# A change to a kernel

A Trainium2 kernel in raw Bass. Each change is traced through the code before it is run; then its result is given, and at the end why.

## The inputs

From the reference program:

~~~python
kernel_name = 'mk_xattn_ffn_d4_seqx_r8_f9d2dc'
~~~

The reference program's inputs, by name, type and shape:

~~~text
x: float32 [16, 128, 256]
ctx_2048: float32 [16, 128, 256]
fside_S2_0: float32 [128]
mask_SxS2_bc0: bool [128, 128]
mask_BxS2_bk0: bool [16, 128]
L0_xattn_Wq: float32 [256, 256]
L0_xattn_bq: float32 [256]
L0_xattn_Wk: float32 [64, 256]
L0_xattn_bk: float32 [64]
L0_xattn_Wv: float32 [64, 256]
L0_xattn_bv: float32 [64]
L0_xattn_Wo: float32 [256, 256]
L0_xattn_bo: float32 [256]
L0_ffn_w_gate: float32 [1024, 256]
L0_ffn_w_up: float32 [1024, 256]
L0_ffn_w_down: float32 [256, 1024]
L1_xattn_k: float32 [16, 256]
L1_ffn_w_norm: float32 [256]
L1_ffn_w_router: float32 [256, 32]
L1_ffn_w_gate: float32 [32, 256, 176]
L1_ffn_w_up: float32 [32, 256, 176]
L1_ffn_w_down: float32 [32, 176, 256]
L1_ffn_sw_gate: float32 [256, 704]
L1_ffn_sw_up: float32 [256, 704]
L1_ffn_sw_down: float32 [704, 256]
L1_ffn_w_shared_gate: float32 [256, 1]
L2_xattn_Wq: float32 [256, 256]
L2_xattn_Wk: float32 [64, 256]
L2_xattn_Wv: float32 [64, 256]
L2_xattn_Wfc: float32 [256, 256]
L2_xattn_bfc: float32 [256]
L2_ffn_Wr: float32 [16, 256]
L2_ffn_bias: float32 [16]
L2_ffn_Wg: float32 [16, 256, 128]
L2_ffn_Wu: float32 [16, 256, 128]
L2_ffn_Wd: float32 [16, 128, 256]
L2_ffn_sWg: float32 [256, 128]
L2_ffn_sWu: float32 [256, 128]
L2_ffn_sWd: float32 [128, 256]
L3_ffn_gate_kernel: float32 [256, 8]
L3_ffn_wi_0: float32 [8, 256, 256]
L3_ffn_wi_1: float32 [8, 256, 256]
L3_ffn_wo: float32 [8, 256, 256]
~~~

## The kernel

This version passes the check below. Parts that the changes do not touch are left out, as marked.

~~~python
from contextlib import ExitStack, contextmanager
import numpy as np
import concourse.bass as bass
from concourse import mybir
P = 128
B = 16
T = B * P
D = 256
KC = D // P
H, HD = 32, 8
G = 8
R = H // G
# ... lines 13 to 53 left out
def after(t, n):
    return not isinstance(t, int) or t >= n
def ahead(t, n, total=B):
    return not isinstance(t, int) or t + n < total
EPS_Q = float(np.float32(1e-5))
FF = 1024
# ... lines 60 to 64 left out
class Core:
    def __init__(self, nc, ctx, dram):
# ... lines 67 to 85 left out
        self.identb = self.sb("identb", [P, P], BF16)
        self.head_of_row = self.sb("head_of_row", [P, R])
# ... lines 88 to 91 left out
        self.ctxT = self.sb("ctxT_all", [P, KC, B, P], F32, self.early)
# ... lines 93 to 129 left out
def load_inputs(core):
    nc, dram = core.nc, core.dram
    with core.stage() as st:
        const = core.sem("load_const", st)
        x_in = [core.sem(f"x_in{n}", st) for n in range(B // X_PART)]
        band = core.sb("load_band", [P, 4, R], F32, st)
# ... lines 136 to 143 left out
        def _(pool):
            pool.memset(core.minus_half[:, :], -0.5).then_inc(const, 1)
            pool.memset(core.ident[:, :], 0.0).then_inc(const, 1)
            pool.memset(core.identb[:, :], 0.0).then_inc(const, 1)
            pool.wait_ge(const, 3)
            for m in (core.ident, core.identb):
# ... lines 150 to 153 left out
            pool.affine_select(out=band[:, :, :].rearrange("p g r -> p (g r)"), in_=band[:, :, :].rearrange("p g r -> p (g r)"), compare_op=ALU.is_ge, fill=0.0, base=0,
                               pattern=[[-HD, P // HD]], channel_multiplier=1).then_inc(const, 1)
            pool.wait_ge(const, 7)
            pool.affine_select(out=band[:, :, :].rearrange("p g r -> p (g r)"), in_=band[:, :, :].rearrange("p g r -> p (g r)"), compare_op=ALU.is_ge, fill=0.0, base=HD - 1,
                               pattern=[[HD, P // HD]], channel_multiplier=-1).then_inc(const, 1)
        @block.vector
        def _(dve):
# ... lines 161 to 164 left out
            dve.tensor_copy(core.same_block[:, :].rearrange("p (h i) -> p h i", i=HD),
                            band[:, :, :].rearrange("p g r -> p (g r)").unsqueeze(2).broadcast_to([P, P // HD, HD]))
            dve.drain()
            for rows, width in ((core.head_of_row, HD), (core.odd_head_of_row, 16)):
# ... lines 169 to 174 left out
def load_ahead(core, sp):
    for n, key in enumerate(("l0f_wg", "l0f_wu", "l0f_wd")):
        sp.dma_start(core.ffn_raw[n][:, :], core.dram[key]).then_inc(core.ffn_in[n], 16)
    sp.dma_start(core.had[:, :], core.dram["had"]).then_inc(core.had_in, 16)
    for c in range(KC):
        sp.dma_start(core.ctxT[:, c, :, :], core.dram["ctxT"][:, :, c, :].rearrange("b p t -> p b t"))\
# ... lines 181 to 183 left out
def hold_experts(core, name, ctx):
    E, FE = EXPERTS[name]
    FCH = min(FE, P)
    core.experts[name] = (core.sb(f"{name}_w_gu_all", [P, E * KC * 2 * FE], F32, ctx),
                          core.sb(f"{name}_w_d_all", [FCH, E * (FE // FCH) * D], F32, ctx))
def load_experts(core, sp, name):
    w_gu_all, w_d_all = core.experts[name]
    E = EXPERTS[name][0]
# ... lines 192 to 194 left out
def gqa_attention(core, name, w, masked):
    nc, dram = core.nc, core.dram
    with core.stage() as st:
# ... lines 198 to 201 left out
        wq, wk, wo = (sb(n, [P, KC, D]) for n in ("wq", "wk", "wo"))
        wv = sb("wv", [P, KC, G * HD])
        bias_o = sb("bias_o", [P, D])
        if masked:
            bias_q, bias_k = sb("bias_q", [P, KC]), sb("bias_k", [P, KC])
            bias_v = sb("bias_v", [P, G * HD])
            pad_u8, pair_u8 = sb("pad_u8", [P, T], U8), sb("pair_u8", [P, P], U8)
            pad_neg, pair_neg = sb("pad_neg", [P, T], BF16), sb("pair_neg", [P, P], BF16)
            mask = [sb(f"mask{u}", [P, P], BF16) for u in range(2)]
        ctxT = [sb(f"ctxT{u}", [P, KC, P]) for u in range(2)]
        xn = sb("xn", [P, D])
        xnT = sb("xnT", [P, KC, P])
        qT, kT = [sb(f"qT{u}", [P, KC, P]) for u in range(2)], sb("kT", [P, KC, P])
        k_head = [sb(f"k_head{u}", [P, KC, R, P]) for u in range(2)]
        v_aug = [sb(f"v_aug{u}", [P, G, 32]) for u in range(2)]
        neg_max = sb("neg_max", [P, 4, R])
        prob = [sb(f"prob{s}", [P, W4]) for s in range(8)]
        probT = [sb(f"probT{s}", [P, W4]) for s in range(8)]
        o_sb = [sb(f"o_sb{c}", [P, W4]) for c in range(2)]
        recip = sb("recip", [P, R, 4])
        attn = [sb(f"attn{u}", [P, D]) for u in range(2)]
        attnT = sb("attnT", [P, KC, P])
        y_sb = sb("y_sb", [P, D])
        ps_s = [core.ps(f"{name}_ps_s{s}", [P, W4], F32, st) for s in range(4)]
# ... lines 226 to 236 stand in the diff
        rstd_done = sem("rstd_done")
        block = st.enter_context(nc.Block())
        @block.sync
        def _(sp):
            def load_ctx(b, u):
                sp.dma_start(ctxT[u][:, :, :], dram["ctxT"][bass.ds(b, 1)].rearrange("a p c t -> p (a c) t"))\
                  .then_inc(ctx_in[u], 16)
            load_ctx(0, 0)
            for buf, key in ((wq, "wq"), (wk, "wk"), (wv, "wv"), (wo, "wo")):
                sp.dma_start(buf[:, :, :], dram[w[key]]).then_inc(w_in, 16)
            sp.dma_start(bias_o[:, :], dram[w["bo"]].partition_broadcast(P)).then_inc(w_in, 16)
            if masked:
                sp.dma_start(bias_q[:, :], dram[w["bq"]]).then_inc(w_in, 16)
                sp.dma_start(bias_k[:, :], dram[w["bk"]]).then_inc(w_in, 16)
                sp.dma_start(bias_v[:, :], dram[w["bv"]].partition_broadcast(P)).then_inc(w_in, 16)
                sp.dma_start(pair_u8[:, :], dram["pair_mask"]).then_inc(w_in, 16)
                sp.dma_start(pad_u8[:, :], dram["pad_mask"].partition_broadcast(P)).then_inc(w_in, 16)
            load_ctx(1, 1)
            if masked:
# ... lines 256 to 262 stand in the diff
        @block.gpsimd
        def _(pool):
            all_rstd(pool, core, rstd_done)
            for u in range(2):
                pool.memset(v_aug[u][:, :, :], 0.0).then_inc(const_done, 1)
            pool.wait_ge(const_done, 2)
            for u in range(2):
                pool.memset(v_aug[u][:, :, HD], 1.0).then_inc(const_done, 1)
            if masked:
                pool.wait_ge(w_in, 16 * n_loads)
                pool.tensor_scalar(pair_neg[:, :], pair_u8[:, :], NEG, 1.0, ALU.mult, ALU.mult)
                pool.tensor_scalar(pad_neg[:, :], pad_u8[:, :], NEG, 1.0, ALU.mult, ALU.mult)
                pool.drain()
            def spread(b, u):
                if after(b, 2):
                    pool.wait_ge(s_put, b * G - G)
# ... lines 279 to 285 stand in the diff
                                       core.head_of_row[:, :].unsqueeze(2).broadcast_to([P, R, P]), ALU.mult)\
                        .then_inc(k_spread, 1)
            over_tiles(pool, spread)
        @block.vector
        def _(dve):
            def xn_of(b):
                if after(b, 1):
# ... lines 293 to 300 stand in the diff
                    dve.tensor_tensor(v_aug[u][:, :, 0:HD], psv, bias_v[:, :].rearrange("p (g d) -> p g d", g=G),
                                      ALU.add).then_inc(v_done, 1)
                else:
                    dve.tensor_copy(v_aug[u][:, :, 0:HD], psv).then_inc(v_done, 1)
            def find_max(b, c, j):
                n = b * G + 4 * c + j
                dve.wait_ge(s_put, n + 1)
                dve.tensor_reduce(neg_max[:, j, :], ps_s[j][:, :].rearrange("p (r k) -> p r k", r=R),
                                  AX.X, ALU.max, negate=True).then_inc(max_done, 1)
            def copy_probT(b, c, j):
                n = b * G + 4 * c + j
                dve.wait_ge(t_put, n + 1)
                if after(b, 1) and j == 0:
                    dve.wait_ge(pv_put, b * 2 + c - 1)
                dve.tensor_copy(probT[4 * c + j][:, :], ps_t[j % 2][:, :]).then_inc(t_done, 1)
            def weigh(b, u, c):
                dve.wait_ge(r_put, b * 2 + c + 1)
                o = ps_o[:, :].rearrange("p (r g e) -> p r g e", r=R, g=4)
                dve.reciprocal(recip[:, :, :], o[:, :, :, HD])
                dve.drain()
                if c == 0 and after(b, 2):
                    dve.wait_ge(a_put, b - 1)
                dve.tensor_tensor(attn[u][:, c * P:c * P + P].rearrange("p (g r d) -> p r g d", g=4, r=R),
                                  o[:, :, :, 0:HD], recip[:, :, :].unsqueeze(3).broadcast_to([P, R, 4, HD]),
                                  ALU.mult).then_inc(attn_done, 1)
            def add_to_x(b):
                dve.wait_ge(y_put, b + 1)
                dve.tensor_tensor(y_sb[:, :], ps_io[:, D:2 * D], bias_o[:, :], ALU.add).then_inc(y_read, 1)
                dve.drain()
# ... lines 330 to 365 stand in the diff
        def _(act):
# ... lines 367 to 389 stand in the diff
                if after(b, 1):
                    act.wait_ge(t_put, n - 7)
                for r in range(R):
                    last = act.activation(prob[4 * c + j][:, r * P:r * P + P], ps_s[j][:, r * P:r * P + P], ACT.Exp,
                                          bias=neg_max[:, j, r:r + 1])
                last.then_inc(exp_done, 1)
            def copy_o(b, c):
                act.wait_ge(pv_put, b * 2 + c + 1)
# ... lines 398 to 431 stand in the diff
                pe.wait_ge(xn_done, b + 1)
# ... lines 433 to 466 stand in the diff
                        pe.wait_ge(exp_done, b * G + 4 * c + j - 3)
                    pe.matmul(ps_s[j][:, :], qT[u][rows, c, :], k_head[u][rows, c, :, :].rearrange("p r k -> p (r k)"),
                              start=not masked, stop=True).then_inc(s_put, 1)
            def turn_prob(b, c, j):
                n = b * G + 4 * c + j
                pe.wait_ge(exp_done, n + 1)
                if c or j >= 2 or after(b, 1):
                    pe.wait_ge(t_done, n - 1)
                for r in range(R):
                    last = pe.transpose(ps_t[j % 2][:, r * P:r * P + P], prob[4 * c + j][:, r * P:r * P + P],
                                        core.ident[:, :])
                last.then_inc(t_put, 1)
            def weigh_values(b, c, u):
                pe.wait_ge(t_done, b * G + 4 * c + 4)
                if c == 0:
                    pe.wait_ge(v_done, b + 1)
                if c or after(b, 1):
                    pe.wait_ge(attn_done, b * 2 + c)
                for j in range(4):
                    last = pe.matmul(ps_o[32 * j:32 * j + 32, :], v_aug[u][:, 4 * c + j, :], probT[4 * c + j][:, :],
                                     start=True, stop=True)
                last.then_inc(pv_put, 1)
            def turn_o(b, c):
                pe.wait_ge(o_done, b * 2 + c + 1)
                for r in range(R):
                    last = pe.transpose(ps_o[:, r * P:r * P + P], o_sb[c][:, r * P:r * P + P], core.ident[:, :])
# ... lines 493 to 502 stand in the diff
            def project_out(b):
                pe.wait_ge(a_done, b + 1)
                for c in range(KC):
# ... lines 506 to 545 stand in the diff
            project_out(B - 1)
def channel_attention(core, name):
    nc, dram = core.nc, core.dram
    CH, CD = 8, 16
    with core.stage() as st:
        def sb(n, shape, dt=F32):
            return core.sb(f"{name}_{n}", shape, dt, st)
        def sem(n):
            return core.sem(f"{name}_{n}", st)
        ctxT = [sb(f"ctxT{u}", [P, KC, P]) for u in range(2)]
        ctx = [sb(f"ctx{u}", [P, D]) for u in range(2)]
        xn = [sb(f"xn{u}", [P, D]) for u in range(2)]
        q_head = [sb(f"q_head{u}", [P, 2, D]) for u in range(2)]
        v_aug = [sb(f"v_aug{u}", [P, KC, CH, 32]) for u in range(2)]
        neg_max = sb("neg_max", [P, 4, 2])
        prob = [sb(f"prob{s}", [P, W4]) for s in range(8)]
        probT = [sb(f"probT{s}", [P, W4]) for s in range(8)]
        o_sb = [sb(f"o_sb{c}", [P, D]) for c in range(2)]
        recip = sb("recip", [P, 2, 4])
        attn = [sb(f"attn{u}", [P, 2, P]) for u in range(2)]
        ps_s = [core.ps(f"{name}_ps_s{s}", [P, W4], F32, st) for s in range(4)]
# ... lines 567 to 569 left out
        (const_done, xn_done, q_spread, v_done, s_put, max_done, exp_done, t_put, t_done_v, t_done_a, pv_put, o_done,
         r_put, attn_done, a_put, x_done) = (sem(n) for n in (
             "const_done", "xn_done", "q_spread", "v_done", "s_put", "max_done", "exp_done", "t_put",
             "t_done_v", "t_done_a", "pv_put", "o_done", "r_put", "attn_done", "a_put", "x_done"))
        ctx_in = [sem(f"ctx_in{u}") for u in range(2)]
        rstd_done = sem("rstd_done")
        block = st.enter_context(nc.Block())
        def ctx_loaded(eng, b, u):
            eng.wait_ge(ctx_in[u], (b - u) * 16 + 32)
        @block.sync
        def _(sp):
            def load_ctx(b, u):
                sp.dma_start(ctxT[u][:, :, :], dram["ctxT"][bass.ds(b, 1)].rearrange("a p c t -> p (a c) t"))\
                  .then_inc(ctx_in[u], 16)
                sp.dma_start(ctx[u][:, :], dram["ctx"][bass.ds(b, 1)].rearrange("a p d -> p (a d)"))\
                  .then_inc(ctx_in[u], 16)
            load_ctx(0, 0)
            load_ctx(1, 1)
            with sp.Fori(0, (B - 2) // 2) as i:
                for u in range(2):
                    sp.wait_ge(s_put, i * (2 * CH) + (u + 1) * CH)
                    sp.wait_ge(v_done, i * 2 + u + 1)
# ... lines 592 to 594 left out
        def _(pool):
            all_rstd(pool, core, rstd_done)
            for u in range(2):
                pool.memset(v_aug[u][:, :, :, :], 0.0).then_inc(const_done, 1)
            pool.wait_ge(const_done, 2)
            for u in range(2):
                pool.memset(v_aug[u][:, :, :, CD], 1.0).then_inc(const_done, 1)
            def spread(b, u):
                pool.wait_ge(xn_done, b + 1)
                if after(b, 2):
                    pool.wait_ge(s_put, b * CH - CH)
                pool.tensor_tensor(q_head[u][:, :, :], xn[u][:, :].unsqueeze(1).broadcast_to([P, 2, D]),
                                   core.odd_head_of_row[:, :].unsqueeze(2).broadcast_to([P, 2, D]), ALU.mult)\
# ... lines 608 to 610 left out
        def _(dve):
            def xn_of(b, u):
                if after(b, 2):
                    dve.wait_ge(q_spread, b - 1)
                normalise(dve, core, xn[u][:, :], b).then_inc(xn_done, 1)
            def find_max(b, c, j):
                dve.wait_ge(s_put, b * CH + 4 * c + j + 1)
                dve.tensor_reduce(neg_max[:, j, :], ps_s[j][:, :].rearrange("p (r k) -> p r k", r=2),
                                  AX.X, ALU.max, negate=True).then_inc(max_done, 1)
            def copy_probT(b, c, j):
                dve.wait_ge(t_put, b * CH + 4 * c + j + 1)
                if after(b, 1):
                    dve.wait_ge(pv_put, b * 2 + c - 1)
                dve.tensor_copy(probT[4 * c + j][:, :], ps_t[j % 2][:, :]).then_inc(t_done_v, 1)
            def weigh(b, u, c):
                dve.wait_ge(r_put, b * 2 + c + 1)
                o = ps_o[:, :].rearrange("p (m h e) -> p m h e", m=2, h=4)
                dve.reciprocal(recip[:, :, :], o[:, :, :, CD])
                dve.drain()
                if c == 0 and after(b, 2):
                    dve.wait_ge(a_put, b - 1)
                out = attn[u][:, :, :].rearrange("p m (h two d) -> p m h two d", two=2, d=CD)
                dve.tensor_tensor(out[:, :, :, c, :], o[:, :, :, 0:CD],
                                  recip[:, :, :].unsqueeze(3).broadcast_to([P, 2, 4, CD]), ALU.mult).then_inc(attn_done, 1)
            def add_to_x(b):
                dve.wait_ge(a_put, b + 1)
                dve.tensor_tensor(core.xt(b), core.xt(b), ps_out[:, :], ALU.add).then_inc(x_done, 1)
                dve.drain()
                row_stats(dve, core, b)
            def batch(b, u):
                for c in range(2):
                    if c == 0 and ahead(b, 1):
                        xn_of(b + 1, 1 - u)
                    find_max(b, c, 0)
                    find_max(b, c, 1)
                    before = (b, 0) if c else (b - 1, 1)
                    if c or after(b, 1):
                        copy_probT(*before, 1)
                    find_max(b, c, 2)
                    find_max(b, c, 3)
                    if c == 0 and after(b, 2):
                        add_to_x(b - 2)
                    if c or after(b, 1):
                        copy_probT(*before, 3)
                    if after(b, 1):
                        weigh(b - 1, 1 - u, c)
            dve.wait_ge(rstd_done, 1)
            xn_of(0, 0)
            over_tiles(dve, batch)
            copy_probT(B - 1, 1, 1)
            copy_probT(B - 1, 1, 3)
            weigh(B - 1, 1, 0)
            add_to_x(B - 2)
            weigh(B - 1, 1, 1)
            add_to_x(B - 1)
            finish_stats(dve, core)
        @block.scalar
        def _(act):
            def values(b, u):
                ctx_loaded(act, b, u)
                if after(b, 2):
                    act.wait_ge(pv_put, b * 2 - 2)
                act.activation(v_aug[u][:, :, :, 0:CD], ctxT[u][:, :, :].rearrange("p c (h d) -> p c h d", h=CH),
                               ACT.Copy).then_inc(v_done, 1)
            def exps(b, c, j):
                n = b * CH + 4 * c + j
                act.wait_ge(max_done, n + 1)
                if after(b, 1):
                    act.wait_ge(t_put, n - 7)
                for m in range(2):
                    last = act.activation(prob[4 * c + j][:, m * D:m * D + D], ps_s[j][:, m * D:m * D + D], ACT.Exp,
                                          bias=neg_max[:, j, m:m + 1])
                last.then_inc(exp_done, 1)
            def copy_probT(b, c, j):
                act.wait_ge(t_put, b * CH + 4 * c + j + 1)
                if after(b, 1):
                    act.wait_ge(pv_put, b * 2 + c - 1)
                act.activation(probT[4 * c + j][:, :], ps_t[j % 2][:, :], ACT.Copy).then_inc(t_done_a, 1)
            def copy_o(b, c):
                act.wait_ge(pv_put, b * 2 + c + 1)
                if after(b, 1):
                    act.wait_ge(r_put, b * 2 + c - 1)
                act.activation(o_sb[c][:, :], ps_o[:, :], ACT.Copy).then_inc(o_done, 1)
            def batch(b, u):
                for c in range(2):
                    before = (b, 0) if c else (b - 1, 1)
                    exps(b, c, 0)
                    if c or after(b, 1):
                        copy_probT(*before, 0)
                    exps(b, c, 1)
                    exps(b, c, 2)
                    if c or after(b, 1):
                        copy_probT(*before, 2)
                    exps(b, c, 3)
                    if after(b, 1):
                        copy_o(b - 1, c)
                    if c == 1 and ahead(b, 1):
                        values(b + 1, 1 - u)
            act.wait_ge(const_done, 4)
# ... lines 710 to 716 left out
        def _(pe):
            def scores(b, c, u):
                if c == 0:
                    ctx_loaded(pe, b, u)
                    pe.wait_ge(q_spread, b + 1)
                for m in range(2):
                    for j in range(4):
                        rows = slice(32 * j, 32 * j + 32)
                        if m == 0 and (c or after(b, 1)):
                            pe.wait_ge(exp_done, b * CH + 4 * c + j - 3)
                        mm = pe.matmul(ps_s[j][:, m * D:m * D + D], q_head[u][rows, c, m * P:m * P + P], ctx[u][rows, :],
                                       start=True, stop=True)
                        if m:
                            mm.then_inc(s_put, 1)
            def turn_prob(b, c, j):
                n = b * CH + 4 * c + j
                pe.wait_ge(exp_done, n + 1)
                if c or j >= 2 or after(b, 1):
                    pe.wait_ge((t_done_a, t_done_v)[j % 2], b * 4 + 2 * c + j // 2)
                for m in range(2):
                    for k in range(2):
                        last = pe.transpose(ps_t[j % 2][:, k * D + m * P:k * D + m * P + P],
                                            prob[4 * c + j][:, m * D + k * P:m * D + k * P + P], core.ident[:, :])
                last.then_inc(t_put, 1)
            def weigh_values(b, c, u):
                pe.wait_ge(t_done_a, b * 4 + 2 * c + 2)
                pe.wait_ge(t_done_v, b * 4 + 2 * c + 2)
                if c == 0:
                    pe.wait_ge(v_done, b + 1)
                if c or after(b, 1):
                    pe.wait_ge(attn_done, b * 2 + c)
                for k in range(2):
                    for j in range(4):
                        last = pe.matmul(ps_o[32 * j:32 * j + 32, :], v_aug[u][:, k, 2 * j + c, :],
                                         probT[4 * c + j][:, k * D:k * D + D], start=(k == 0), stop=(k == 1))
                last.then_inc(pv_put, 1)
            def turn_o(b, c):
                pe.wait_ge(o_done, b * 2 + c + 1)
                for m in range(2):
                    last = pe.transpose(ps_o[:, m * P:m * P + P], o_sb[c][:, m * P:m * P + P], core.ident[:, :])
                last.then_inc(r_put, 1)
            def turn_attn(b, u):
                pe.wait_ge(attn_done, b * 2 + 2)
                if after(b, 1):
                    pe.wait_ge(x_done, b)
                for m in range(2):
                    last = pe.transpose(ps_out[:, m * P:m * P + P], attn[u][:, m, :], core.ident[:, :])
                last.then_inc(a_put, 1)
            def batch(b, u):
                for c in range(2):
# ... lines 767 to 769 left out
                    before = (b, 0) if c else (b - 1, 1)
# ... lines 771 to 790 left out
def hadamard_ffn(core, name):
    nc, dram = core.nc, core.dram
    with core.stage() as st:
# ... lines 794 to 798 left out
        wq = [sb(f"w_int{n}", [P, KC * FF], BF16) for n in range(3)]
# ... lines 800 to 828 left out
        (const_done, sum_done, mean_put, scale_done, w_rounded, w_done, xq_done, deq_done, xqT_put, xqT_done, gate_put,
         up_put, silu_done, prod_done, mixed_done, mixT_put, mixT_done, had_put, b_scale, round_done, hq_done,
         hqT_put, hqT_done, y_put, x_done) = (sem(n) for n in (
# ... lines 832 to 837 left out
        def _(pool):
            all_rstd(pool, core, rstd_done)
            pool.memset(ones[:, :], 1.0).then_inc(const_done, 1)
            pool.memset(magic[:, :], MAGIC).then_inc(const_done, 1)
# ... lines 842 to 854 left out
        def _(dve):
# ... lines 856 to 864 left out
            def clip_weights():
                for n in range(3):
# ... lines 867 to 869 left out
                    dve.tensor_scalar(wq[n][:, :], raw[n][:, :], MAGIC, None, ALU.subtract).then_inc(w_done, 1)
# ... lines 871 to 909 left out
            def add_to_x(t, u):
                dve.wait_ge(y_put, t + 1)
                dve.scalar_tensor_tensor(out=core.xt(t), in0=ps_y, scalar=b_deq[u][:, :], in1=core.xt(t),
                                         op0=ALU.mult, op1=ALU.add).then_inc(x_done, 1)
                dve.drain()
                row_stats(dve, core, t)
# ... lines 916 to 936 left out
        def _(act):
            def copy_xqT(t, u):
# ... lines 939 to 941 left out
                act.activation(xqT[u][:, :, :].rearrange("p c t -> p (c t)"), ps_xqT, ACT.Copy).then_inc(xqT_done, 1)
# ... lines 943 to 948 left out
            def copy_mixedT(t, half):
# ... lines 950 to 952 left out
                act.activation(mixedT[:, half * W4:half * W4 + W4], ps_t[:, :], ACT.Copy).then_inc(mixT_done, 1)
# ... lines 954 to 1077 left out
def gated_long_conv(core, name):
# ... lines 1079 to 1081 left out
    with core.stage() as st:
# ... lines 1083 to 1086 left out
        ctxT, taps = core.ctxT, core.taps
# ... lines 1088 to 1093 left out
        ctx_in = [sem(f"ctx_in{r}") for r in range(RING)]
# ... lines 1095 to 1241 left out
def moe_ffn(core, name, E, K, FE, capacity=None, shared=0, rms=False, biased=False, renorm=False, top_softmax=False,
# ... lines 1243 to 1250 left out
    with core.stage() as st:
# ... lines 1252 to 1266 left out
        before, onesb = sb("before", [P, P], BF16), sb("onesb", [P, P], BF16)
# ... lines 1268 to 1296 left out
        if biased:
            bias = sb("bias", [P, E])
# ... lines 1299 to 1888 left out
STAGES = {
# ... lines 1890 to 1895 left out
    "L0A": lambda core: gqa_attention(core, "l0a", dict(
        wq="l0a_wq", wk="l0a_wk", wv="l0a_wv", wo="l0a_wo", bq="l0a_bq", bk="l0a_bk", bv="l0a_bv", bo="l0a_bo"), True),
    "L2A": lambda core: gqa_attention(core, "l2a", dict(
        wq="l2a_wq", wk="l2a_wk", wv="l2a_wv", wo="l2a_wo", bo="l2a_bo"), False),
# ... lines 1900 to 1903 left out
        core = Core(nc, ctx, dram)
        core.out = out
# ... lines 1906 to 1980 left out
~~~

## The check

Each version is built for the chip and then run in the instruction-level simulator with its race detector on. The run must end, and the outputs must be finite and agree with the reference within bounds. A version can fail by a data race, a semaphore race, a deadlock, NaN or inf, wrong values, a read of memory that it has not written, or a refusal by the build. The simulator fills memory that was never written with NaN and refuses most reads of bytes that still belong to an earlier tile.

## Change 1, to the kernel above

~~~diff
--- before.py
+++ after.py
@@ -226,11 +226,11 @@
         ps_t = [core.ps(f"{name}_ps_t{s}", [P, W4], F32, st) for s in range(2)]
         ps_o = core.ps(f"{name}_ps_o", [P, W4], F32, st)
         ps_io = core.ps(f"{name}_ps_io", [P, W4], F32, st)
-        (w_in, const_done, mask_done, xn_done, xnT_put, xnT_done, qk_put, qk_done,
-         k_spread, v_put, v_done, s_put, max_done, exp_done, t_put, t_done, pv_put, o_done, r_put, attn_done,
+        (w_in, const_done, mask_done, xn_done, xnT_put, xnT_done, q_put, q_done, kv_put, k_done,
+         k_spread, v_done, s_put, max_done, exp_done, t_put, t_done, pv_put, o_done, r_put, attn_done,
          a_put, a_done, y_put, y_read) = (sem(n) for n in (
-             "w_in", "const_done", "mask_done", "xn_done", "xnT_put", "xnT_done", "qk_put",
-             "qk_done", "k_spread", "v_put", "v_done", "s_put", "max_done", "exp_done", "t_put", "t_done",
+             "w_in", "const_done", "mask_done", "xn_done", "xnT_put", "xnT_done", "q_put", "q_done",
+             "kv_put", "k_done", "k_spread", "v_done", "s_put", "max_done", "exp_done", "t_put", "t_done",
              "pv_put", "o_done", "r_put", "attn_done", "a_put", "a_done", "y_put", "y_read"))
         ctx_in = [sem(f"ctx_in{u}") for u in range(2)]
         n_loads = 10 if masked else 5
@@ -256,7 +256,7 @@
                 load_ahead(core, sp)
             with sp.Fori(0, (B - 2) // 2) as i:
                 for u in range(2):
-                    sp.wait_ge(v_put, i * 2 + u + 1)
+                    sp.wait_ge(kv_put, i * 2 + u + 1)
                     load_ctx(i * 2 + u + 2, u)
             if not masked:
                 load_experts(core, sp, "l2f")
@@ -279,7 +279,7 @@
                 if masked:
                     pool.tensor_tensor(mask[u][:, :], pair_neg[:, :], pad_neg[:, bass.ds(b * P, P)], ALU.add)\
                         .then_inc(mask_done, 1)
-                pool.wait_ge(qk_done, b * 4 + 4)
+                pool.wait_ge(k_done, b * 2 + 2)
                 for c in range(KC):
                     pool.tensor_tensor(k_head[u][:, c, :, :],
                                        kT[:, c:c + 1, :].broadcast_to([P, R, P]),
@@ -293,8 +293,8 @@
                     dve.wait_ge(xnT_put, b)
                 normalise(dve, core, xn[:, :], b).then_inc(xn_done, 1)
             def values(b, u):
-                dve.wait_ge(v_put, b + 1)
-                psv = ps_io[:, 0:G * HD].rearrange("p (g d) -> p g d", g=G)
+                dve.wait_ge(kv_put, b + 1)
+                psv = ps_io[:, D:D + G * HD].rearrange("p (g d) -> p g d", g=G)
                 if after(b, 2):
                     dve.wait_ge(pv_put, b * 2 - 2)
                 if masked:
@@ -330,36 +330,50 @@
                 dve.tensor_tensor(core.xt(b), core.xt(b), y_sb[:, :], ALU.add)
                 dve.drain()
                 row_stats(dve, core, b)
+            def copy_attnT(b):
+                dve.wait_ge(a_put, b + 1)
+                if after(b, 1):
+                    dve.wait_ge(y_put, b)
+                dve.tensor_copy(attnT[:, :, :].rearrange("p c t -> p (c t)"), ps_io[:, 0:D]).then_inc(a_done, 1)
             def batch(b, u):
-                for c in range(2):
-                    if c == 0 and ahead(b, 1):
-                        xn_of(b + 1)
-                    for j in range(4):
-                        find_max(b, c, j)
-                    before = (b, 0) if c else (b - 1, 1)
-                    if c or after(b, 1):
-                        copy_probT(*before, 0)
-                        copy_probT(*before, 1)
-                    if c == 0 and after(b, 2):
-                        add_to_x(b - 2)
-                    if c or after(b, 1):
-                        copy_probT(*before, 2)
-                        copy_probT(*before, 3)
-                    if c == 1 and ahead(b, 1):
-                        values(b + 1, 1 - u)
-                    if after(b, 1):
-                        weigh(b - 1, 1 - u, c)
+                if after(b, 2):
+                    weigh(b - 2, u, 1)
+                if ahead(b, 1):
+                    xn_of(b + 1)
+                for j in range(4):
+                    find_max(b, 0, j)
+                if ahead(b, 1):
+                    values(b + 1, 1 - u)
+                if after(b, 1):
+                    copy_probT(b - 1, 1, 0)
+                    copy_probT(b - 1, 1, 1)
+                if after(b, 2):
+                    copy_attnT(b - 2)
+                if after(b, 1):
+                    copy_probT(b - 1, 1, 2)
+                    copy_probT(b - 1, 1, 3)
+                if after(b, 2):
+                    add_to_x(b - 2)
+                if after(b, 1):
+                    weigh(b - 1, 1 - u, 0)
+                for j in range(4):
+                    find_max(b, 1, j)
+                for j in range(4):
+                    copy_probT(b, 0, j)
             dve.wait_ge(rstd_done, 1)
             xn_of(0)
             dve.wait_ge(w_in, 16 * n_loads)
             dve.wait_ge(const_done, 4)
             values(0, 0)
             over_tiles(dve, batch)
+            weigh(B - 2, 0, 1)
             for j in range(4):
                 copy_probT(B - 1, 1, j)
+            copy_attnT(B - 2)
+            add_to_x(B - 2)
             weigh(B - 1, 1, 0)
-            add_to_x(B - 2)
             weigh(B - 1, 1, 1)
+            copy_attnT(B - 1)
             add_to_x(B - 1)
             finish_stats(dve, core)
         @block.scalar
@@ -367,23 +381,29 @@
             def copy_xnT(b):
                 act.wait_ge(xnT_put, b + 1)
                 if after(b, 1):
-                    act.wait_ge(qk_put, b)
+                    act.wait_ge(q_put, b)
                 act.activation(xnT[:, :, :].rearrange("p c t -> p (c t)"), ps_io[:, 0:D], ACT.Copy)\
                     .then_inc(xnT_done, 1)
-            def copy_qk(b, u):
-                act.wait_ge(qk_put, b + 1)
+            def copy_k(b):
+                act.wait_ge(kv_put, b + 1)
                 if after(b, 1):
                     act.wait_ge(k_spread, b * 2)
+                for c in range(KC):
+                    if masked:
+                        act.activation(kT[:, c, :], ps_io[:, c * P:c * P + P], ACT.Identity, bias=bias_k[:, c:c + 1])\
+                            .then_inc(k_done, 1)
+                    else:
+                        act.activation(kT[:, c, :], ps_io[:, c * P:c * P + P], ACT.Copy).then_inc(k_done, 1)
+            def copy_q(b, u):
+                act.wait_ge(q_put, b + 1)
                 if after(b, 2):
                     act.wait_ge(s_put, b * G - G)
-                for n, (to, bias) in enumerate(((kT, "k"), (qT[u], "q"))):
-                    for c in range(KC):
-                        src = ps_io[:, (KC - KC * n + c) * P:(KC - KC * n + c + 1) * P]
-                        if masked:
-                            act.activation(to[:, c, :], src, ACT.Identity,
-                                           bias=(bias_q if bias == "q" else bias_k)[:, c:c + 1]).then_inc(qk_done, 1)
-                        else:
-                            act.activation(to[:, c, :], src, ACT.Copy).then_inc(qk_done, 1)
+                for c in range(KC):
+                    src = ps_io[:, D + c * P:D + c * P + P]
+                    if masked:
+                        act.activation(qT[u][:, c, :], src, ACT.Identity, bias=bias_q[:, c:c + 1]).then_inc(q_done, 1)
+                    else:
+                        act.activation(qT[u][:, c, :], src, ACT.Copy).then_inc(q_done, 1)
             def exps(b, c, j):
                 n = b * G + 4 * c + j
                 act.wait_ge(max_done, n + 1)
@@ -398,34 +418,32 @@
                 if after(b, 1):
                     act.wait_ge(r_put, b * 2 + c - 1)
                 act.activation(o_sb[c][:, :], ps_o[:, :], ACT.Copy).then_inc(o_done, 1)
-            def copy_attnT(b):
-                act.wait_ge(a_put, b + 1)
+            def batch(b, u):
+                exps(b, 0, 0)
+                exps(b, 0, 1)
+                if ahead(b, 1):
+                    copy_k(b + 1)
+                exps(b, 0, 2)
+                exps(b, 0, 3)
                 if after(b, 1):
-                    act.wait_ge(y_put, b)
-                act.activation(attnT[:, :, :].rearrange("p c t -> p (c t)"), ps_io[:, 0:D], ACT.Copy)\
-                    .then_inc(a_done, 1)
-            def batch(b, u):
-                for c in range(2):
-                    exps(b, c, 0)
-                    exps(b, c, 1)
-                    if c == 1 and ahead(b, 1):
-                        copy_qk(b + 1, 1 - u)
-                    if c == 0 and after(b, 2):
-                        copy_attnT(b - 2)
-                    exps(b, c, 2)
-                    exps(b, c, 3)
-                    if after(b, 1):
-                        copy_o(b - 1, c)
-                    if c == 0 and ahead(b, 1):
-                        copy_xnT(b + 1)
+                    copy_o(b - 1, 0)
+                exps(b, 1, 0)
+                exps(b, 1, 1)
+                if ahead(b, 1):
+                    copy_xnT(b + 1)
+                exps(b, 1, 2)
+                exps(b, 1, 3)
+                if ahead(b, 1):
+                    copy_q(b + 1, 1 - u)
+                if after(b, 1):
+                    copy_o(b - 1, 1)
             copy_xnT(0)
             act.wait_ge(w_in, 16 * n_loads)
-            copy_qk(0, 0)
+            copy_q(0, 0)
+            copy_k(0)
             over_tiles(act, batch)
             copy_o(B - 1, 0)
-            copy_attnT(B - 2)
             copy_o(B - 1, 1)
-            copy_attnT(B - 1)
         @block.tensor
         def _(pe):
             def turn_xn(b):
@@ -433,34 +451,41 @@
                 if after(b, 3):
                     pe.wait_ge(y_read, b - 2)
                 elif b:
-                    pe.wait_ge(v_done, b)
+                    pe.wait_ge(k_done, b * 2 + 2)
+                    pe.wait_ge(v_done, b + 1)
                 for c in range(KC):
                     last = pe.transpose(ps_io[:, c * P:c * P + P], xn[:, c * P:c * P + P], core.ident[:, :])
                 last.then_inc(xnT_put, 1)
-            def project_qk(b, u):
+            def project_q(b):
                 pe.wait_ge(xnT_done, b + 1)
+                for m in range(KC):
+                    for c in range(KC):
+                        last = pe.matmul(ps_io[:, D + m * P:D + m * P + P], wq[:, c, m * P:m * P + P], xnT[:, c, :],
+                                         start=(c == 0), stop=(c == KC - 1))
+                last.then_inc(q_put, 1)
+            def project_kv(b, u):
                 pe.wait_ge(ctx_in[u], (b - u) * 8 + 16)
-                for n, (wt, src) in enumerate(((wq, xnT), (wk, ctxT[u]))):
-                    for m in range(KC):
-                        for c in range(KC):
-                            last = pe.matmul(ps_io[:, (n * KC + m) * P:(n * KC + m + 1) * P],
-                                             wt[:, c, m * P:m * P + P], src[:, c, :], start=(c == 0), stop=(c == KC - 1))
-                last.then_inc(qk_put, 1)
-            def project_v(b, u):
-                pe.wait_ge(qk_done, b * 4 + 4)
+                pe.wait_ge(q_done, b * 2 if after(b, 1) else 2)
+                for m in range(KC):
+                    for c in range(KC):
+                        pe.matmul(ps_io[:, m * P:m * P + P], wk[:, c, m * P:m * P + P], ctxT[u][:, c, :],
+                                  start=(c == 0), stop=(c == KC - 1))
                 for c in range(KC):
-                    last = pe.matmul(ps_io[:, 0:G * HD], ctxT[u][:, c, :], wv[:, c, :], start=(c == 0), stop=(c == KC - 1))
-                last.then_inc(v_put, 1)
+                    last = pe.matmul(ps_io[:, D:D + G * HD], ctxT[u][:, c, :], wv[:, c, :], start=(c == 0), stop=(c == KC - 1))
+                last.then_inc(kv_put, 1)
+            def masks(b, c, u):
+                if not masked:
+                    return
+                if c == 0:
+                    pe.wait_ge(mask_done, b + 1)
+                for j in range(4):
+                    if c or after(b, 1):
+                        pe.wait_ge(exp_done, b * G + 4 * c + j - 3)
+                    pe.matmul(ps_s[j][:, :].rearrange("p (r k) -> p r k", r=R), core.identb[:, :],
+                              mask[u][:, :].unsqueeze(1).broadcast_to([P, R, P]), start=True, stop=False)
             def scores(b, c, u):
-                if masked:
-                    if c == 0:
-                        pe.wait_ge(mask_done, b + 1)
-                    for j in range(4):
-                        if c or after(b, 1):
-                            pe.wait_ge(exp_done, b * G + 4 * c + j - 3)
-                        pe.matmul(ps_s[j][:, :].rearrange("p (r k) -> p r k", r=R), core.identb[:, :],
-                                  mask[u][:, :].unsqueeze(1).broadcast_to([P, R, P]), start=True, stop=False)
                 pe.wait_ge(k_spread, b * 2 + c + 1)
+                pe.wait_ge(q_done, b * 2 + c + 1)
                 for j in range(4):
                     rows = slice(32 * j, 32 * j + 32)
                     if not masked and (c or after(b, 1)):
@@ -493,10 +518,11 @@
                 last.then_inc(r_put, 1)
             def turn_attn(b, u):
                 pe.wait_ge(attn_done, b * 2 + 2)
-                if not ahead(b, 2):
+                if ahead(b, 3):
+                    pe.wait_ge(k_done, b * 2 + 8)
+                    pe.wait_ge(v_done, b + 4)
+                elif b == B - 1:
                     pe.wait_ge(y_read, b)
-                else:
-                    pe.wait_ge(v_done, b + 3)
                 for c in range(KC):
                     last = pe.transpose(ps_io[:, c * P:c * P + P], attn[u][:, c * P:c * P + P], core.ident[:, :])
                 last.then_inc(a_put, 1)
@@ -506,40 +532,49 @@
                     last = pe.matmul(ps_io[:, D:2 * D], attnT[:, c, :], wo[:, c, :], start=(c == 0), stop=(c == KC - 1))
                 last.then_inc(y_put, 1)
             def batch(b, u):
-                for c in range(2):
-                    scores(b, c, u)
-                    if c == 0 and after(b, 2):
-                        turn_attn(b - 2, u)
-                    if c == 1 and ahead(b, 1):
-                        project_qk(b + 1, 1 - u)
-                    before = (b, 0) if c else (b - 1, 1)
-                    if c or after(b, 1):
-                        turn_prob(*before, 0)
-                        turn_prob(*before, 1)
-                    if after(b, 1):
-                        weigh_values(b - 1, c, 1 - u)
-                    if c == 0 and after(b, 2):
-                        project_out(b - 2)
-                    if c == 1 and ahead(b, 1):
-                        project_v(b + 1, 1 - u)
-                    if c or after(b, 1):
-                        turn_prob(*before, 2)
-                        turn_prob(*before, 3)
-                    if c == 0 and ahead(b, 1):
-                        turn_xn(b + 1)
-                    if after(b, 1):
-                        turn_o(b - 1, c)
+                masks(b, 0, u)
+                if after(b, 2):
+                    turn_o(b - 2, 1)
+                scores(b, 0, u)
+                if ahead(b, 1):
+                    project_kv(b + 1, 1 - u)
+                if after(b, 1):
+                    turn_prob(b - 1, 1, 0)
+                    turn_prob(b - 1, 1, 1)
+                    weigh_values(b - 1, 0, 1 - u)
+                if after(b, 2):
+                    turn_attn(b - 2, u)
+                if after(b, 1):
+                    turn_prob(b - 1, 1, 2)
+                    turn_prob(b - 1, 1, 3)
+                if after(b, 2):
+                    project_out(b - 2)
+                masks(b, 1, u)
+                if after(b, 1):
+                    turn_o(b - 1, 0)
+                scores(b, 1, u)
+                if ahead(b, 1):
+                    turn_xn(b + 1)
+                turn_prob(b, 0, 0)
+                turn_prob(b, 0, 1)
+                if after(b, 1):
+                    weigh_values(b - 1, 1, 1 - u)
+                if ahead(b, 1):
+                    project_q(b + 1)
+                turn_prob(b, 0, 2)
+                turn_prob(b, 0, 3)
             turn_xn(0)
             pe.wait_ge(w_in, 16 * n_loads)
-            project_qk(0, 0)
-            project_v(0, 0)
+            project_q(0)
+            project_kv(0, 0)
             over_tiles(pe, batch)
+            turn_o(B - 2, 1)
             for j in range(4):
                 turn_prob(B - 1, 1, j)
             weigh_values(B - 1, 0, 1)
-            turn_o(B - 1, 0)
             turn_attn(B - 2, 0)
             project_out(B - 2)
+            turn_o(B - 1, 0)
             weigh_values(B - 1, 1, 1)
             turn_o(B - 1, 1)
             turn_attn(B - 1, 1)
~~~

### Trace

1. Hunks in order.
- Semaphores: `qk_put`, `qk_done` and `v_put` go; `q_put`, `q_done`, `kv_put` and `k_done` come.
- `sync` reloads `ctxT[u]` on `kv_put`.
- Pool `spread` waits `k_done >= b*2+2`.
- DVE `values` waits `kv_put` and reads `ps_io[:, D:D+64]`.
- DVE gains `copy_attnT`; `batch` and the tail are reordered, with `values(b+1)` ahead of `copy_probT(b-1, 1, *)` and `weigh(b-2, u, 1)` first.
- ACT splits `copy_qk` into `copy_k` and `copy_q`, loses `copy_attnT`, and `batch` is reordered.
- PE `turn_xn`: new waits. `project_qk` and `project_v` become `project_q` and `project_kv`; `masks` is split from `scores`.
- PE `turn_attn`: new waits. PE `batch` and tail are reordered, with `weigh_values(b-1, 1)` near the end of the tile.

2. Names and counts. `q_done` and `k_done` rise by 2 a tile; `kv_put`, `q_put` and `v_done` by 1. `project_kv(b)` waits `q_done >= b*2 if after(b, 1) else 2`. Is this one tile short? `project_kv(b+1)` is issued early in tile b, before `project_q(b+1)`, so the last Q in `ps_io` is tile b's, whose copy brings `q_done` to 2(b+1), the awaited value. In the prologue, `project_q(0)` then `project_kv(0)` wait 2. The count is right.

3. `sync`: `load_ctx(i*2+u+2, u)` waits `kv_put >= i*2+u+1`. Both projections that read `ctxT[u]` come before the `last.then_inc(kv_put, 1)`, so the reload is safe. `scores` waits `q_done >= b*2+c+1`, which matches the `qT[u][rows, c, :]` it reads.

4. `ps_io` is 512 fp32 columns, one 2 KiB bank. Who reads it after `project_kv`? `copy_k` on ACT reads columns 0–255 after `act.wait_ge(kv_put, b + 1)`, and `values` on DVE reads 256–319 after `dve.wait_ge(kv_put, b + 1)`. No wait orders the two. The Trainium skill's page on PSUM says that ScalarE and VectorE on one bank and quadrant at once collide even when both only read, at disjoint columns too. Formerly `project_v` waited for `qk_done`, which kept them apart. This is a possible bank conflict, depending on timing.

5. Is `values(0, 0)` ordered before `project_kv(1)`? PE between them has `masks(0,0)` (waits `mask_done`) and `scores(0,0)` (waits `k_spread >= 1`, `q_done >= 1`), then `ctx_in[1]` and `q_done >= 2`. `k_spread` comes from Pool after `k_done >= 2`, so the K copy is ordered. Nothing here waits for `v_done >= 1`. So PE's writes and DVE's read of `ps_io` have no edge at tile 0. Later tiles are covered: `turn_xn(1)` waits `v_done >= 2`, for instance. This is a second possible race.

6. `turn_attn` in the last tiles. In tile 15, `turn_attn(13)` takes neither branch (13+3 is not below 16, and 13 is not 15). Can ACT's `copy_q(15)` still read the bank? `turn_o(13, 1)` earlier in that tile waits `o_done >= 28`, from `copy_o(13, 1)`, which follows `copy_q(15)` on ACT, a strict FIFO engine by the skill's PSUM page. `turn_attn(14)` waits `attn_done >= 30`, from `weigh(14, 0, 1)`, which DVE issues after `add_to_x(13)` and its drain. `turn_attn(15)` waits `y_read >= 15`. These close.

7. Now the reordered queues against each other. Tile 0 first.
DVE runs `xn_of(1)`, `find_max(0,0,0..3)`, `values(1,1)` (`after(1, 2)` is false, so no `pv_put` wait), `find_max(0,1,*)`, `copy_probT(0,0,0..3)`. PE runs `project_kv(1)`, `scores(0,1)`, `turn_xn(1)`, `turn_prob(0,0,0)`, `turn_prob(0,0,1)`, `project_q(1)`, `turn_prob(0,0,2)`, `turn_prob(0,0,3)`. The waits `t_done >= n-1` for n = 2 and 3 need 1 and 2, supplied by `copy_probT(0,0,0)` and `(0,0,1)`. Tile 0 ends with `t_done` = 4, `pv_put` = 0.

8. Tile 1, DVE. `xn_of(2)`, then `find_max(1,0,0..3)`, then `values(2, 0)`. The last executes `dve.wait_ge(kv_put, b + 1)` with 3, met by `project_kv(2)`, and, since `after(2, 2)` is true, `dve.wait_ge(pv_put, b * 2 - 2)` with 2. Only after that come `copy_probT(0, 1, 0)` to `(0, 1, 3)`. So until `pv_put` reaches 2, `t_done` stays at 4.

9. Tile 1, PE. `masks(1,0)`, `scores(1,0)`, `project_kv(2)`. Then `turn_prob(0,1,0)`: n = 4, `t_done >= 3`, met. `turn_prob(0,1,1)`: n = 5, `t_done >= 4`, met. `weigh_values(0, 0, 0)`: `t_done >= 4`, `v_done >= 1`, met; `pv_put` becomes 1. `turn_attn` is skipped. `turn_prob(0,1,2)`: n = 6, `pe.wait_ge(t_done, n - 1)` asks for 5.

10. Can anything lift `t_done` to 5? In this stage its only increment is in DVE `copy_probT`, and the next one, `copy_probT(0,1,0)`, stands behind `values(2, 0)`. Can anything lift `pv_put` to 2? Its only increment is in `weigh_values`, and the second is `weigh_values(0, 1, 0)`, issued on PE after `turn_prob(0,1,2)`, `masks(1,1)`, `scores(1,1)` and more. It also waits `t_done >= 0*8 + 4 + 4 = 8` itself. So DVE waits for `pv_put` 2 while PE, holding 1, waits for `t_done` 5. Both queues are in order, so this is a cycle.

11. Does some unprinted line break the cycle? `over_tiles` is left out, but any form of it runs tile 1's bodies with these bounds; a symbolic b makes `after` true as well, so the wait would remain. The old order put `values(b+1)` in the c = 1 half, after `copy_probT(b-1, 1, *)` and `copy_probT(b, 0, *)`, with `weigh_values(b-1, 1)` issued on PE as soon as `turn_prob(b, 0, 0)` and `(b, 0, 1)` were. The wait could be met there.

12. Steady tiles repeat it: `values(b+1)` needs `pv_put >= 2b`, from `weigh_values(b-1, 1)`, which needs `t_done >= 8b`, from the `copy_probT(b-1, 1, 3)` that stands after `values(b+1)` on DVE.

13. Weighing. The bank conflict of step 4 and the missing edge of step 5 are real, but they need overlapping timing or a detector that flags the missing order. The cycle of steps 8–10 is met in tile 1 on every schedule, in both uses of the function. The forecast is a deadlock: DVE stuck in `values(2, 0)` and PE in `turn_prob(0, 1, 2)`; a race report is the second possibility.

Verdict before the run: it deadlocks (chance of passing: 2 in 100).

### Result

The version failed with a data race.

~~~text
PsumBankConflict: PSUM bank conflict (core 0): Activation READ(l0a_ps_io) and the earlier DVE READ(l0a_ps_io) both use PSUM bank 7, partitions 0-31, and nothing orders them: the earlier instruction is DVE instruction #40 and engine Activation is only synchronized with DVE instructions through #39.
Prior Instruction I-280 : DVE TensorTensor wait:S[l0a_kv_put]>=1 out=[dt.float32@l0a_v_aug0_set:[[256, 128], [32, 8], [1, 8]]] in=[dt.float32@l0a_ps_io_set+256:[[512, 128], [1, 64]], dt.float32@l0a_bias_v_set:[[64, 128], [1, 64]]] op=AluOpType.add  update:S[l0a_v_done]++1
Current Instruction I-785 : ACT Activation wait:S[l0a_kv_put]>=1 out=[dt.float32@l0a_kT_set:[[256, 128], [1, 128]]] in=[dt.float32@l0a_ps_io_set:[[512, 128], [1, 128]], dt.float32@l0a_bias_k_set:[[2, 128], [1, 1]], 1, 0] func=ActivationFunctionType.Identity  update:S[l0a_k_done]++1
~~~

## Trying a fix

Step 4 found it: DVE #40 (I-280) and ACT I-785 read bank 7 after the same `l0a_kv_put` wait. `values` must wait for `k_done`. Step 5's edge needs `v_done` in `project_kv`; the cycle of steps 8–10 needs V staged outside `v_aug` until `pv_put`.

~~~diff
--- before.py
+++ after.py
@@ -215,4 +215,5 @@
         k_head = [sb(f"k_head{u}", [P, KC, R, P]) for u in range(2)]
         v_aug = [sb(f"v_aug{u}", [P, G, 32]) for u in range(2)]
+        v_sb = sb("v_sb", [P, G * HD])
         neg_max = sb("neg_max", [P, 4, R])
         prob = [sb(f"prob{s}", [P, W4]) for s in range(8)]
@@ -228,8 +229,8 @@
         ps_io = core.ps(f"{name}_ps_io", [P, W4], F32, st)
         (w_in, const_done, mask_done, xn_done, xnT_put, xnT_done, q_put, q_done, kv_put, k_done,
-         k_spread, v_done, s_put, max_done, exp_done, t_put, t_done, pv_put, o_done, r_put, attn_done,
+         k_spread, v_done, v_ready, s_put, max_done, exp_done, t_put, t_done, pv_put, o_done, r_put, attn_done,
          a_put, a_done, y_put, y_read) = (sem(n) for n in (
              "w_in", "const_done", "mask_done", "xn_done", "xnT_put", "xnT_done", "q_put", "q_done",
-             "kv_put", "k_done", "k_spread", "v_done", "s_put", "max_done", "exp_done", "t_put", "t_done",
+             "kv_put", "k_done", "k_spread", "v_done", "v_ready", "s_put", "max_done", "exp_done", "t_put", "t_done",
              "pv_put", "o_done", "r_put", "attn_done", "a_put", "a_done", "y_put", "y_read"))
         ctx_in = [sem(f"ctx_in{u}") for u in range(2)]
@@ -293,14 +294,18 @@
                     dve.wait_ge(xnT_put, b)
                 normalise(dve, core, xn[:, :], b).then_inc(xn_done, 1)
+            def take_values(b):
+                dve.wait_ge(kv_put, b + 1)
+                dve.wait_ge(k_done, b * 2 + 2)
+                if after(b, 1):
+                    dve.wait_ge(v_ready, b)
+                if masked:
+                    dve.tensor_tensor(v_sb[:, :], ps_io[:, D:D + G * HD], bias_v[:, :], ALU.add).then_inc(v_done, 1)
+                else:
+                    dve.tensor_copy(v_sb[:, :], ps_io[:, D:D + G * HD]).then_inc(v_done, 1)
             def values(b, u):
-                dve.wait_ge(kv_put, b + 1)
-                psv = ps_io[:, D:D + G * HD].rearrange("p (g d) -> p g d", g=G)
+                dve.wait_ge(v_done, b + 1)
                 if after(b, 2):
                     dve.wait_ge(pv_put, b * 2 - 2)
-                if masked:
-                    dve.tensor_tensor(v_aug[u][:, :, 0:HD], psv, bias_v[:, :].rearrange("p (g d) -> p g d", g=G),
-                                      ALU.add).then_inc(v_done, 1)
-                else:
-                    dve.tensor_copy(v_aug[u][:, :, 0:HD], psv).then_inc(v_done, 1)
+                dve.tensor_copy(v_aug[u][:, :, 0:HD], v_sb[:, :].rearrange("p (g d) -> p g d", g=G)).then_inc(v_ready, 1)
             def find_max(b, c, j):
                 n = b * G + 4 * c + j
@@ -344,5 +349,5 @@
                     find_max(b, 0, j)
                 if ahead(b, 1):
-                    values(b + 1, 1 - u)
+                    take_values(b + 1)
                 if after(b, 1):
                     copy_probT(b - 1, 1, 0)
@@ -361,8 +366,11 @@
                 for j in range(4):
                     copy_probT(b, 0, j)
+                if ahead(b, 1):
+                    values(b + 1, 1 - u)
             dve.wait_ge(rstd_done, 1)
             xn_of(0)
             dve.wait_ge(w_in, 16 * n_loads)
             dve.wait_ge(const_done, 4)
+            take_values(0)
             values(0, 0)
             over_tiles(dve, batch)
@@ -467,4 +475,6 @@
                 pe.wait_ge(ctx_in[u], (b - u) * 8 + 16)
                 pe.wait_ge(q_done, b * 2 if after(b, 1) else 2)
+                if after(b, 1):
+                    pe.wait_ge(v_done, b)
                 for m in range(KC):
                     for c in range(KC):
@@ -505,5 +515,5 @@
                 pe.wait_ge(t_done, b * G + 4 * c + 4)
                 if c == 0:
-                    pe.wait_ge(v_done, b + 1)
+                    pe.wait_ge(v_ready, b + 1)
                 if c or after(b, 1):
                     pe.wait_ge(attn_done, b * 2 + c)
~~~

`take_values` reads the bank after `copy_k` and needs no `pv_put`, so `copy_probT(b-1, 1, *)` can follow. `values(b+1)` fills `v_aug` at the end of tile b, by which point `weigh_values(b-1, 1)` has all it needs, and `v_ready` orders its readers. `project_kv(1)` now waits for the first V read. The new buffer costs 256 bytes a partition and one semaphore; the left-out space totals and `over_tiles` are the remaining risk. Chance of passing: 85 in 100.

The patched version passed the check.

The pass confirms the patch as a whole; no run tested a hunk alone, and the patched version was not run on a chip. It cures the fault: `dve.wait_ge(k_done, b * 2 + 2)` orders the two reads. It gives up their overlap and adds one DVE copy a tile through `v_sb`. By the code, the new `v_done` wait in `project_kv` is needed for `project_kv(1)`, issued in tile 0, and implied afterwards. The try's word "needs" is too strong for the staging of V: `v_sb` breaks the cycle, but no run shows that it is the only way.

## Why change 1 failed

Two engines may not use one PSUM bank and quadrant unordered, even when both read disjoint columns; the message and the Trainium skill's PSUM page both bear this out. Before the change, `pe.wait_ge(qk_done, b * 4 + 4)` held the V projection back until ACT's copies were done. A chip would be harmed if the reads overlap: the page reports wrong data and status 1004.

The trace in hindsight. Step 13 went wrong. Step 4 had the right pair, but step 13 said the faults "need overlapping timing or a detector that flags the missing order" and put the cycle first. The check states that the race detector is on, and a missing order is what it reports. Program order pointed the same way: `values(0, 0)` stands before `over_tiles(dve, batch)`, and `copy_k(0)` before `over_tiles(act, batch)`, while the cycle needs tile 1.

The cycle itself recounts correctly by the code: `values(2, 0)` wants `pv_put` 2, while `turn_prob(0, 1, 2)` wants `t_done` 5 from a copy queued behind it. It is a likely second fault, which no run showed. The patched version lacks it, because `take_values(2)` empties the bank into `v_sb` and the `pv_put` wait of `values(2, 0)` now stands behind the `copy_probT(0, 1, *)` of tile 1 that `weigh_values(0, 1, 0)` needs.

Step 5's missing edge is also sound by the code, and no run showed it. The patched `project_kv` closes it with `pe.wait_ge(v_done, b)`.

To carry over. When a change lets one semaphore release two engines, check whether their accesses share a PSUM bank and quadrant, reads included, and whether another wait orders them. With a race detector on, rank an unordered pair in the prologue ahead of a deadlock that needs a later tile.
